# A change to a kernel

A Trainium2 kernel in raw Bass. Each change is traced through the code before it is run; then its result is given, and at the end why.

## The inputs

The reference program's inputs, by name, type and shape:

~~~text
x: float32 [4, 512, 512]
cond_2048: float32 [4, 512]
fside_BxSx1_0: float32 [4, 512, 1]
L0_cond_ada_w: float32 [512, 3072]
L0_cond_ada_b: float32 [3072]
L0_cond_qkv_w: float32 [512, 6144]
L0_cond_qkv_b: float32 [6144]
L0_cond_out_w: float32 [2048, 512]
L0_cond_out_b: float32 [512]
L0_cond_ffn_w1: float32 [512, 2048]
L0_cond_ffn_b1: float32 [2048]
L0_cond_ffn_w2: float32 [2048, 512]
L0_cond_ffn_b2: float32 [512]
L1_cond_b: float32 [512]
L2_cond_coupling: float32 [512, 512]
L2_cond_bias: float32 [512]
~~~

## The kernel

This version passes the check below. Parts that the changes do not touch are left out, as marked.

~~~python
import concourse.bass as bass
from concourse import mybir
from contextlib import ExitStack
F32 = mybir.dt.float32
I32 = mybir.dt.int32
BF16 = mybir.dt.bfloat16
F32R = mybir.dt.float32r
ACT = mybir.ActivationFunctionType
ALU = mybir.AluOpType
AX = mybir.AxisListType
P = 128
B, T, D = 4, 512, 512
TC, DC = T // P, D // P
NTILE = B * TC
HEADS, DH = 16, 128
INNER = HEADS * DH
MLP = 2048
MC = MLP // P
QSCALE = DH ** -0.5
LN_EPS = 1e-6
# ... lines 21 to 27 stand in the diff
        self.nc, self.ends = nc, {}
        def sb(name, shape, dt=F32):
            tensor = ctx.enter_context(nc.sbuf_tensor(name, shape, dt))
            self.ends[name] = nc.sbuf_base
            return tensor
        self.tok = sb("tok", [P, NTILE, D])
        self.acc = sb("acc", [P, NTILE, D])
        self.feat = sb("feat", [P, DC, B, T])
        self.gate = sb("gate", [P, 2, B, D])
        self.work = sb("work", [P, 22400])
        self.ident = sb("ident", [P, P])
        self.sel = sb("sel", [B, B, P])
        self.condT = sb("condT", [P, DC, B])
        self.adaT = sb("adaT", [P, 4, DC, B])
        self.out_b = sb("out_b", [P, D])
        self.b2 = sb("b2", [P, D])
        self.vecT = sb("vecT", [P, VECS])
        self.b1T = self.vecT[:, 0:MC]
        self.emb_s = self.vecT[:, MC:MC + NTILE]
        self.convbT = self.vecT[:, 32:32 + DC]
        self.cbiasT = self.vecT[:, 36:36 + DC]
        self.qkv_bT = self.vecT[:, 40:40 + 3 * HEADS].rearrange("p (t h) -> p t h", t=3)
        self.stats = sb("stats", [P, NTILE, 6])
        self.mv = sb("mv", [P, NTILE, 2])
        self.rstd = sb("rstd", [P, 2, NTILE])
        self.small = sb("small", [P, 64])
        self.psum = [ctx.enter_context(nc.psum_tensor(f"bank{i}", [P, 512], F32)) for i in range(8)]
        self.const_ready = ctx.enter_context(nc.semaphore("const_ready"))
        self.vec_loaded = ctx.enter_context(nc.semaphore("vec_loaded"))
        self.vecT_ready = ctx.enter_context(nc.semaphore("vecT_ready"))
        self.x_reloaded = [ctx.enter_context(nc.semaphore(f"x_reloaded{b}")) for b in range(B)]
        self.w1_loaded = ctx.enter_context(nc.semaphore("w1_loaded"))
        self.coupling_loaded = ctx.enter_context(nc.semaphore("coupling_loaded"))
    def rounded(self, name, within, start, shape):
        n = 1
        for k in within.shape[1:]:
            n *= k
        first = self.ends[within.name] - 4 * (n - start)
        return self.nc.alloc_sbuf_tensor_at(name, [P] + shape, F32R, offset=first)
    def cut(self, start, shape):
        n = 1
        for s in shape:
            n *= s
        flat = self.work[:, start:start + n]
        if len(shape) == 1:
            return flat
        names = "abc"[:len(shape)]
        return flat.rearrange(f"p ({' '.join(names)}) -> p {' '.join(names)}",
                              **{k: v for k, v in zip(names, shape)})
def layernorm_engines(nc, ctx, mem, block_name, src, shift, norm, cond_ready):
    def sem(name):
        return ctx.enter_context(nc.semaphore(f"{block_name}_{name}"))
    stat, var_ready, std_ready, norm_ready, turned, act_out, dve_out = (
        sem(n) for n in ("stat", "var_ready", "std_ready", "norm_ready", "turned", "act_out", "dve_out"))
    bank = mem.psum[4:8]
    def dve(e, src_ready):
        for b in range(B):
            src_ready(e, b)
            tiles = range(b * TC, (b + 1) * TC)
            for t in tiles:
                e.bn_stats(mem.stats[:, t], src[:, t]).then_inc(stat, 1)
            for n, t in enumerate(tiles):
                e.wait_ge(stat, (2 * b) * TC + n + 1)
                e.bn_aggr(mem.mv[:, t], mem.stats[:, t]).then_inc(stat, 1)
            e.wait_ge(stat, (2 * b + 2) * TC)
            e.tensor_scalar(mem.rstd[:, 0, b * TC:(b + 1) * TC], mem.mv[:, b * TC:(b + 1) * TC, 1],
                            LN_EPS, None, ALU.add).then_inc(var_ready, 1)
            e.wait_ge(std_ready, 2 * b + 1)
# ... lines 96 to 100 left out
            for n, t in enumerate(tiles):
                e.tensor_scalar(norm[:, b % 2, n], src[:, t], mem.mv[:, t, 0:1],
                                mem.rstd[:, 1, t:t + 1], ALU.subtract, ALU.mult).then_inc(norm_ready, 1)
            cond_ready(e)
            for c in (1, 3):
                e.wait_ge(turned, DC * b + c + 1)
                e.tensor_scalar(mem.feat[:, c, b], bank[c][:, :], mem.adaT[:, shift + 1, c, b:b + 1],
                                mem.adaT[:, shift, c, b:b + 1], ALU.mult, ALU.add).then_inc(dve_out, 1)
    def act(e):
        for b in range(B):
# ... lines 111 to 114 left out
            for c in (0, 2):
                e.wait_ge(turned, DC * b + c + 1)
                e.activation(mem.feat[:, c, b], bank[c][:, :], ACT.Identity,
                             bias=mem.adaT[:, shift, c, b:b + 1],
                             scale=mem.adaT[:, shift + 1, c, b:b + 1]).then_inc(act_out, 1)
    def pe(e):
        for b in range(B):
            e.wait_ge(norm_ready, TC * (b + 1))
            for c in range(DC):
                if b >= 1:
                    e.wait_ge(act_out if c % 2 == 0 else dve_out, 2 * (b - 1) + c // 2 + 1)
                for n in range(TC):
                    last = e.transpose(bank[c][:, n * P:(n + 1) * P], norm[:, b % 2, n, c * P:(c + 1) * P],
                                       mem.ident[:, :])
                last.then_inc(turned, 1)
    return dve, act, pe, turned, act_out, dve_out
def prepare(nc, mem, a):
# ... lines 132 to 135 left out
    ada_b, cond = rows[:, 0:6 * D], rows[:, 6 * D:7 * D]
    vec_rows = mem.cut(19456, [P])[0:VECS]
    with ExitStack() as ctx:
        def sem(name):
            return ctx.enter_context(nc.semaphore(name))
        x_loaded = [sem(f"x_loaded{b}") for b in range(B)]
        w_loaded = [sem(f"ada_w_loaded{n}") for n in range(6)]
        cond_loaded, adab_loaded, zeroed = sem("cond_loaded"), sem("adab_loaded"), sem("zeroed")
        rows_loaded, rows_turned = sem("rows_loaded"), sem("rows_turned")
        cond_turned, condT_ready = sem("cond_turned"), sem("condT_ready")
        ada_done, ada_ready, ada_turned, adaT_ready = (sem(n) for n in ("ada_done", "ada_ready", "ada_turned", "adaT_ready"))
        gate_done, gate_ready = sem("gate_done"), sem("gate_ready")
        turned_bank, bank = mem.psum[2], mem.psum
# ... lines 149 to 154 left out
        def _(e):
            e.dma_start(cond, a["cond"]).then_inc(cond_loaded, 16)
# ... lines 157 to 170 left out
        def _(e):
# ... lines 172 to 174 left out
            e.affine_select(out=mem.ident[:, :], in_=mem.ident[:, :], compare_op=ALU.not_equal, fill=1.0,
                            base=0, pattern=[[-1, P]], channel_multiplier=1).then_inc(mem.const_ready, 1)
            e.affine_select(out=mem.sel[:, :, :], in_=mem.sel[:, :, :], compare_op=ALU.not_equal, fill=1.0,
                            base=0, pattern=[[-1, B], [0, P]], channel_multiplier=1).then_inc(mem.const_ready, 1)
        @block.scalar
        def _(e):
# ... lines 181 to 184 left out
            for k in range(2):
                for b in range(B):
                    e.wait_ge(gate_done, k * B + b + 1)
                    e.activation(mem.gate[:, k, b], bank[b % 2][:, :], ACT.Copy).then_inc(gate_ready, 1)
        @block.tensor
        def _(e):
            e.wait_ge(mem.const_ready, 2)
            e.wait_ge(cond_loaded, 16)
            for c in range(DC):
                last = e.transpose(turned_bank[:, c * B:(c + 1) * B], cond[:, c * P:(c + 1) * P], mem.ident[0:B, 0:B])
            last.then_inc(cond_turned, 1)
            e.wait_ge(rows_loaded, 80)
            e.transpose(bank[3][:, 256:256 + VECS], vec_rows, mem.ident[0:VECS, 0:VECS]).then_inc(rows_turned, 1)
            e.wait_ge(condT_ready, 1)
            for n in range(6):
# ... lines 200 to 202 left out
                for c in range(DC):
                    last = e.matmul(bank[n % 2][0:B, :], mem.condT[:, c], ada_w[:, c, n * D:(n + 1) * D],
                                    start=(c == 0), stop=(c == DC - 1))
                last.then_inc(ada_done, 1)
            e.wait_ge(ada_ready, 6)
            for i, part in enumerate(PARTS):
                for c in range(DC):
                    at = part * D + c * P
                    last = e.transpose(bank[3][:, (i * DC + c) * B:(i * DC + c + 1) * B], ada[:, at:at + P],
                                       mem.ident[0:B, 0:B])
            last.then_inc(ada_turned, 1)
            ln_pe(e)
            for k, part in enumerate((2, 5)):
                for b in range(B):
                    if k * B + b >= 2:
                        e.wait_ge(gate_ready, k * B + b - 1)
                    e.matmul(bank[b % 2][:, :], mem.sel[:, b, :], ada[:, part * D:(part + 1) * D],
                             start=True, stop=True).then_inc(gate_done, 1)
        @block.vector
        def _(e):
# ... lines 223 to 225 left out
            e.tensor_copy(mem.vecT[:, :], bank[3][:, 256:256 + VECS]).then_inc(mem.vecT_ready, 1)
            e.wait_ge(adab_loaded, 16)
            for n in range(6):
                e.wait_ge(ada_done, n + 1)
                e.tensor_tensor(ada[:, n * D:(n + 1) * D], bank[n % 2][0:B, :], ada_b[:, n * D:(n + 1) * D],
                                ALU.add).then_inc(ada_ready, 1)
            e.wait_ge(ada_turned, 1)
            for i in range(4):
                part = bank[3][:, i * DC * B:(i + 1) * DC * B]
                e.tensor_scalar(mem.adaT[:, i].rearrange("p c b -> p (c b)"), part, float(i % 2), None,
                                ALU.add).then_inc(adaT_ready, 1)
            ln_dve(e, lambda e, b: e.wait_ge(x_loaded[b], 16))
def attention(nc, mem, a):
# ... lines 239 to 252 left out
    q, k = parts("q", T), parts("k", T)
    v_raw = place(T)
    v = parts("v", TC * DH)
    probs = place(TC, T)
    probsT = parts("probsT", TC, T)
    oT = parts("oT", T)
# ... lines 259 to 268 left out
    feat_hi = mem.rounded("feat_hi", mem.tok, 0, [DC, B, T])
    feat_lo = mem.rounded("feat_lo", mem.feat, 0, [DC, B, T])
# ... lines 271 to 275 left out
    with ExitStack() as ctx:
        def sem(name):
            return ctx.enter_context(nc.semaphore(name))
        w_loaded = [sem(f"head_loaded{i}") for i in range(2)]
        scale_set, w_scaled, w_rounded = sem("scale_set"), sem("w_scaled"), sem("w_rounded")
        w_split = [sem(f"head_split{i}") for i in range(2)]
        feat_rounded, x_reloaded = sem("feat_rounded"), mem.x_reloaded
        feat_split = [sem(f"feat_split{b}") for b in range(B)]
        acc_done, bias_scaled, bias_ready = sem("acc_done"), sem("bias_scaled"), sem("bias_ready")
        qkv_done, qk_hi, qkv_ready = sem("qkv_done"), sem("qk_hi"), sem("qkv_ready")
        score_done, max_ready, exp_ready, inv_ready = (
            sem(n) for n in ("score_done", "max_ready", "exp_ready", "inv_ready"))
        v_turned, v_hi, v_ready, p_turned, pT_hi, pT_ready = (
            sem(n) for n in ("v_turned", "v_hi", "v_ready", "p_turned", "pT_hi", "pT_ready"))
        o_done, oT_hi, oT_ready, proj_done = sem("o_done"), sem("oT_hi"), sem("oT_ready"), sem("proj_done")
        bank_qkv, bank_s, bank_o = mem.psum[0:2], mem.psum[2:4], mem.psum[6:8]
        turned_bank = [mem.psum[5], mem.psum[4]] + bank_s
# ... lines 293 to 319 left out
        def _(e):
            def split(i, count, g):
                e.wait_ge(w_loaded[i], 64 * (g + 1))
                wq = w_raw[i].rearrange("p (k t d) -> p k t d", k=DC, t=3)[:, :, 0]
                e.tensor_tensor(wq, wq, scale, ALU.mult).then_inc(w_scaled, 1)
                e.wait_ge(w_scaled, count + 1)
                e.tensor_tensor(w_hi[i][:, :], w_raw[i], ones, ALU.mult).then_inc(w_rounded, 1)
                e.tensor_tensor(ow_hi[i][:, :], ow_raw[i], ones[:, 0:D], ALU.mult).then_inc(w_rounded, 1)
                e.wait_ge(w_rounded, 2 * count + 2)
                e.tensor_tensor(w_lo[i][:, :], w_raw[i], w_hi[i][:, :], ALU.subtract).then_inc(w_split[i], 1)
                e.tensor_tensor(ow_lo[i][:, :], ow_raw[i], ow_hi[i][:, :], ALU.subtract).then_inc(w_split[i], 1)
# ... lines 331 to 334 left out
            for b in (2, 3):
                e.wait_ge(feat_rounded, b + 1)
                e.tensor_tensor(feat_lo[:, :, b], mem.feat[:, :, b], feat_hi[:, :, b], ALU.subtract).then_inc(feat_split[b], 1)
# ... lines 338 to 345 left out
        def pe_qkv(e, g, u, first):
# ... lines 347 to 349 left out
            if first and u < B:
                e.wait_ge(feat_split[b], 1)
            for t in range(3):
                m = n + t
                if not (first and m < 2):
                    e.wait_ge(qkv_ready, 3 * UNITS * g + m - 1)
                for c in range(DC):
                    last = pe_three(e, bank_qkv[m % 2][:, :], (chunk(w_hi[i], c, t), chunk(w_lo[i], c, t)),
                                    (feat_hi[:, c, b], feat_lo[:, c, b]), c == 0, c == DC - 1)
                last.then_inc(qkv_done, 1)
        def pe_project(e, g, u, t, first):
            i, U, m = (u // B) % 2, UNITS * g + u, 5 * u + 1 + t
            if t == 0:
                e.wait_ge(oT_ready, U + 1)
                if not first:
                    e.wait_ge(acc_done, TC * U)
            elif t >= 2:
                e.wait_ge(acc_done, TC * U + t - 1)
            tile = slice(t * P, (t + 1) * P)
            pe_three(e, bank_o[m % 2][:, :], (oT[0][:, tile], oT[1][:, tile]), (ow_hi[i][:, :], ow_lo[i][:, :]),
                     True, True).then_inc(proj_done, 1)
        def pe_pair(e, g, first=False, final=False):
            for u in range(UNITS):
                start = first and u == 0
                U = UNITS * g + u
                if start:
                    pe_qkv(e, g, 0, first)
                e.wait_ge(qkv_ready, 3 * U + 2)
                for t in range(TC):
                    if not (start and t < 2):
                        e.wait_ge(exp_ready, TC * U + t - 1)
                    tile = slice(t * P, (t + 1) * P)
                    pe_three(e, bank_s[t % 2][:, :], (q[0][:, tile], q[1][:, tile]), (k[0][:, :], k[1][:, :]), True, True).then_inc(score_done, 1)
                    if t == 1:
# ... lines 384 to 386 left out
                        for s in range(TC):
                            last = e.transpose(turned_bank[1][:, s * P:(s + 1) * P], v_raw[:, s * P:(s + 1) * P], mem.ident[:, :])
                        last.then_inc(v_turned, 1)
                    if t % 2 == 1 and not start:
                        for n in (t - 1, t):
                            pe_project(e, g, u - 1, n, first and u == 1)
                if not (final and u == UNITS - 1):
                    pe_qkv(e, g, u + 1, first)
                e.wait_ge(exp_ready, TC * U + TC)
                for s in range(TC):
                    if s == 1:
                        e.wait_ge(v_ready, U + 1)
                    for t in range(TC):
                        last = e.transpose(turned_bank[s][:, t * P:(t + 1) * P], probs[:, t, s * P:(s + 1) * P],
                                           mem.ident[:, :])
                    last.then_inc(p_turned, 1)
                if not start:
                    e.wait_ge(acc_done, TC * U - 1)
                for s in range(TC):
                    e.wait_ge(pT_ready, TC * U + s + 1)
                    keys = slice(s * DH, (s + 1) * DH)
                    last = pe_three(e, bank_o[(5 * u) % 2][:, :], (v[0][:, keys], v[1][:, keys]),
                                    (probsT[0][:, s], probsT[1][:, s]), s == 0, s == TC - 1)
                last.then_inc(o_done, 1)
# ... lines 411 to 414 left out
        def _(e):
            pe_pair(e, 0, first=True)
# ... lines 417 to 431 left out
        def act_pair(e, g, first=False, final=False):
            for u in range(UNITS):
                U = UNITS * g + u
                start = first and u == 0
                if start:
                    act_qkv(e, g, 0)
                for t in range(TC):
                    e.wait_ge(max_ready, TC * U + t + 1)
                    if t == 0 and not start:
                        e.wait_ge(p_turned, TC * U)
                        if not (first and u == 1):
# ... lines 443 to 459 left out
        def _(e):
# ... lines 461 to 463 left out
            act_pair(e, 0, first=True)
# ... lines 465 to 467 left out
        def dve_rest(e, out, bank, hi):
            return e.tensor_tensor(out, bank[:, :], hi, ALU.subtract)
        def dve_qk(e, g, u):
            i, U = (u // B) % 2, UNITS * g + u
            for t in range(2):
                e.wait_ge(qk_hi, 2 * U + t + 1)
                hi, lo = (q, k)[t]
                e.scalar_tensor_tensor(out=lo[:, :], in0=bank_qkv[(3 * u + t) % 2][:, :], scalar=pair_bias[:, t, i:i + 1],
                                       in1=hi[:, :], op0=ALU.add, op1=ALU.subtract).then_inc(qkv_ready, 1)
                if t == 0:
                    e.wait_ge(qkv_ready, 3 * U + 1)
        def dve_bias(e, i, head):
            e.tensor_scalar(pair_bias[:, :, i:i + 1], mem.qkv_bT[:, :, bass.ds(head, 1)], 0.0, None, ALU.add).then_inc(bias_ready, 1)
        def dve_project(e, g, u, tiles, first):
            b, U = u % B, UNITS * g + u
            for t in tiles:
                e.wait_ge(proj_done, TC * U + t + 1)
                tile = mem.acc[:, b * TC + t]
                e.scalar_tensor_tensor(out=tile, in0=bank_o[(5 * u + 1 + t) % 2][:, :], scalar=rinv[:, t:t + 1],
                                       in1=mem.out_b[:, :] if first and u < B else tile,
                                       op0=ALU.mult, op1=ALU.add).then_inc(acc_done, 1)
        def dve_pair(e, g, first=False, final=False):
            for u in range(UNITS):
                U = UNITS * g + u
                start = first and u == 0
                if start:
                    dve_qk(e, g, 0)
                for t in range(TC):
# ... lines 496 to 499 left out
                    if t % 2 == 1 and not start:
                        dve_project(e, g, u - 1, (t - 1, t), first)
# ... lines 502 to 506 left out
                if u == 0:
                    if not first:
                        e.wait_ge(qkv_ready, 3 * U)
                        dve_bias(e, 1, 2 * g + 1)
                elif u == B and not final:
# ... lines 512 to 514 left out
                dve_rest(e, v[1][:, :], turned_bank[1], v[0][:, :]).then_inc(v_ready, 1)
# ... lines 516 to 522 left out
            if final:
                dve_project(e, g, UNITS - 1, range(TC), first)
        @block.vector
        def _(e):
            for b in (0, 1):
                e.wait_ge(feat_rounded, b + 1)
                e.tensor_tensor(feat_lo[:, :, b], mem.feat[:, :, b], feat_hi[:, :, b], ALU.subtract).then_inc(feat_split[b], 1)
            e.tensor_scalar(mem.qkv_bT[:, 0], mem.qkv_bT[:, 0], QSCALE, None, ALU.mult).then_inc(bias_scaled, 1)
# ... lines 531 to 535 left out
            dve_pair(e, 0, first=True)
# ... lines 537 to 539 left out
def feed_forward(nc, mem, a):
    w1 = mem.cut(13952, [DC, MLP])
    w2 = mem.cut(0, [MC, D])
    hT = [mem.cut(8192 + i * T, [T]) for i in range(2)]
    norm = mem.work[:, 9216:9216 + 2 * TC * D].rearrange("p (r t d) -> p r t d", r=2, t=TC)
    ffn = [mem.cut(9216 + i * D, [D]) for i in range(TC)]
    with ExitStack() as ctx:
        def sem(name):
            return ctx.enter_context(nc.semaphore(name))
        w2_loaded, gated, resid = sem("w2_loaded"), sem("gated"), sem("resid")
        h_done, hT_ready, y_done, y_out, gated_ffn, x_added = (
            sem(n) for n in ("h_done", "hT_ready", "y_done", "y_out", "gated_ffn", "x_added"))
        ffn_added = sem("ffn_added")
        ln_dve, ln_act, ln_pe, turned, act_out, dve_out = layernorm_engines(nc, ctx, mem, "ln2", mem.acc, 2, norm, lambda e: None)
        bank_h, bank_y = mem.psum[0:2], mem.psum[4:8]
# ... lines 555 to 559 left out
        def _(e):
            for t in range(NTILE):
                e.wait_ge(resid, t + 1)
                e.tensor_tensor(mem.tok[:, t], mem.tok[:, t], mem.acc[:, t], ALU.add).then_inc(x_added, 1)
        @block.tensor
        def _(e):
# ... lines 566 to 570 left out
            def batch(b):
                def hidden(m):
                    if m >= 2:
                        e.wait_ge(hT_ready, MC * b + m - 1)
                    for c in range(DC):
                        last = e.matmul(bank_h[m % 2][:, :], w1[:, c, m * P:(m + 1) * P],
                                        mem.feat[:, c, bass.ds(b, 1)].rearrange("p o t -> p (o t)"),
                                        start=(c == 0), stop=(c == DC - 1))
                    last.then_inc(h_done, 1)
                hidden(0)
                for m in range(MC):
# ... lines 582 to 584 left out
                    for t in range(TC):
                        if m == 0 and t == 0 and not isinstance(b, int):
                            e.wait_ge(y_out, TC * b)
                        last = e.matmul(bank_y[t][:, :], hT[m % 2][:, t * P:(t + 1) * P], w2[:, m],
                                        start=(m == 0), stop=(m == MC - 1))
                    last.then_inc(y_done, 1)
# ... lines 591 to 604 left out
        def _(e):
            def gate_residual(e, b):
                for t in range(b * TC, (b + 1) * TC):
                    e.tensor_tensor(mem.acc[:, t], mem.acc[:, t], mem.gate[:, 0, b], ALU.mult).then_inc(gated, 1)
                e.wait_ge(mem.x_reloaded[b], 16)
                for t in range(b * TC, (b + 1) * TC):
                    e.wait_ge(gated, t + 1)
                    e.tensor_tensor(mem.acc[:, t], mem.acc[:, t], mem.tok[:, t], ALU.add).then_inc(resid, 1)
# ... lines 613 to 616 left out
            def batch(b):
# ... lines 618 to 620 left out
                for t in range(TC):
                    e.tensor_tensor(ffn[t], bank_y[t][:, :], mem.b2[:, :], ALU.add).then_inc(y_out, 1)
                gate = mem.gate[:, 1, bass.ds(b, 1)].rearrange("p o d -> p (o d)")
                for t in range(TC):
                    e.wait_ge(y_out, TC * b + t + 1)
                    e.tensor_tensor(ffn[t], ffn[t], gate, ALU.mult).then_inc(gated_ffn, 1)
                for t in range(TC):
                    e.wait_ge(gated_ffn, TC * b + t + 1)
                    tile = mem.tok[:, bass.ds(TC * b + t, 1)].rearrange("p o d -> p (o d)")
                    e.tensor_tensor(tile, tile, ffn[t], ALU.add).then_inc(ffn_added, 1)
            batch(0)
            with e.Fori(1, B) as b:
                batch(b)
def convolution(nc, mem, a):
    coupling = mem.cut(0, [DC, D])
    couplingT = mem.cut(2048, [DC, D])
    with ExitStack() as ctx:
        def sem(name):
            return ctx.enter_context(nc.semaphore(name))
        turned, copied, tap, tap1 = sem("x_turned"), sem("x_copied"), sem("tap"), sem("tap_first")
        c_turned = sem("coupling_turned")
        bank = mem.psum[0:4]
        block = ctx.enter_context(nc.Block())
        @block.sync
        def _(e):
            e.dma_start(coupling, a["coupling"].rearrange("(c p) n -> p c n", p=P)).then_inc(mem.coupling_loaded, 16)
        @block.tensor
        def _(e):
            n = 0
            for b in range(B):
                for c in range(DC):
                    if n >= 4:
                        e.wait_ge(tap, n - 3)
                    for t in range(TC):
                        last = e.transpose(bank[n % 4][:, t * P:(t + 1) * P], mem.tok[:, b * TC + t, c * P:(c + 1) * P],
                                           mem.ident[:, :])
                    last.then_inc(turned, 1)
                    n += 1
            e.wait_ge(mem.coupling_loaded, 16)
            for c in range(DC):
                for r in range(DC):
                    last = e.transpose(mem.psum[4 + c][:, r * P:(r + 1) * P], coupling[:, r, c * P:(c + 1) * P],
                                       mem.ident[:, :])
                last.then_inc(c_turned, 1)
        @block.scalar
        def _(e):
            for n in range(B * DC):
                b, c = n // DC, n % DC
                e.wait_ge(turned, n + 1)
                e.activation(mem.feat[:, c, b], bank[n % 4][:, :], ACT.Identity,
                             bias=mem.convbT[:, c:c + 1]).then_inc(copied, 1)
            for c in range(DC):
                e.wait_ge(c_turned, c + 1)
                e.activation(couplingT[:, c], mem.psum[4 + c][:, :], ACT.Copy).then_inc(copied, 1)
        @block.vector
        def _(e):
            for n in range(B * DC):
                b, c = n // DC, n % DC
                x = bank[n % 4]
                e.wait_ge(copied, n + 1)
                for back in range(B):
                    if back:
                        e.wait_ge(tap1, n * (B - 1) + back)
                    out = mem.feat[:, c, b, back:]
                    e.scalar_tensor_tensor(out=out, in0=x[:, 0:T - back], scalar=mem.condT[:, c, B - 1 - back:B - back],
                                           in1=out, op0=ALU.mult, op1=ALU.add).then_inc(tap if back == B - 1 else tap1, 1)
def coupled_scan(nc, mem, a):
    N = DC * B
    QT = P // 4
    couplingT = mem.cut(2048, [DC, D])
    at = [4096]
    def state(n=N):
        at[0] += n
        return mem.cut(at[0] - n, [n])
    q, q2, q3, q4, q_new = (state() for _ in range(5))
    p, p2, p3, p4, p_new = (state() for _ in range(5))
    v = [state() for _ in range(4)]
    dq = [state() for _ in range(3)]
# ... lines 699 to 706 stand in the diff
    Q, PP = [q, q2, q3, q4], [p, p2, p3, p4]
# ... lines 708 to 757 stand in the diff
                    if i == 3:
                        e.wait_ge(v_ready, 4 * t + 4)
# ... lines 760 to 780 stand in the diff
                return x[:, :, bass.ds(t, 1)].rearrange("p n o -> p (n o)")
            def step(t, first=False, last=False):
                before = 0 if first else OPS * t - 1
                done = {}
                count = [0]
                def signal(name, instruction):
                    count[0] += 1
                    done[name] = count[0]
# ... lines 789 to 855 stand in the diff
    def place(*shape):
        n = 1
        for k in shape:
            n *= k
        at[0] += n
        return mem.cut(at[0] - n, list(shape))
    ones, before = place(P), place(P)
    eq, rank, one_row = place(NTILE, D), place(2, D), place(D)
    nmax, rsum, rinv = place(NTILE), place(NTILE), place(NTILE)
    count, bit_value, left = (place(B) for _ in range(3))
    candidate, found, bit, taken, next_bit = (place(B).bitcast(I32) for _ in range(5))
    ones16 = place(P).bitcast(BF16)[:, 0:P]
    unused = [place(D) for _ in range(B)]
    mask = [mem.cut(2 * P + b * TC * D // 2, [TC * D // 2]).bitcast(BF16) for b in range(B)]
    row_count, row_before, offset = place(NTILE), place(NTILE), place(NTILE)
    emb_t = mem.gate[:, 0]
    with ExitStack() as ctx:
        def sem(name):
            return ctx.enter_context(nc.semaphore(name))
        emb_loaded, const, turned, copied, max_ready, exp_ready, inv_ready, soft, prod, adj_ready = (
            sem(n) for n in ("emb_loaded", "topk_const", "x4_turned", "x4_copied", "row_max", "row_exp", "row_inv",
                             "row_soft", "adj_product", "adj_ready"))
        mask_ready, summed, counted, chosen = sem("mask_ready"), sem("summed"), sem("counted"), sem("chosen")
        tie, tie_sum, ranked, picked, masked, stored = (
            sem(n) for n in ("tie", "tie_sum", "ranked", "picked", "masked", "stored"))
        bank = mem.psum[0:4]
        block = ctx.enter_context(nc.Block())
        BITS = 31
        STEPS = BITS + 2
        @block.sync
        def _(e):
            for b in range(B):
                e.dma_start(emb_t[:, b], a["cond"][b:b + 1].broadcast_to((P, D))).then_inc(emb_loaded, 16)
            y = a["out"].rearrange("b (t p) d -> b p t d", p=P)
            for b in range(B):
                e.wait_ge(masked, TC * (b + 1))
                e.dma_start(y[b], mem.tok[:, b * TC:(b + 1) * TC]).then_inc(stored, 16)
            e.wait_ge(stored, 16 * B)
        @block.gpsimd
        def _(e):
            e.memset(ones, 1.0).then_inc(const, 1)
            e.memset(ones16, 1.0).then_inc(const, 1)
            e.memset(before, 1.0).then_inc(const, 1)
            e.wait_ge(const, 3)
            e.affine_select(out=before, in_=before, compare_op=ALU.is_gt, fill=0.0, base=0,
                            pattern=[[1, P]], channel_multiplier=-1).then_inc(const, 1)
            for n in range(NTILE):
                t = n % TC
                e.wait_ge(prod, n + 1)
                diag = mem.acc[:, n, t * P:(t + 1) * P]
                e.affine_select(out=diag, in_=diag, compare_op=ALU.not_equal, fill=-3.0e38, base=0,
                                pattern=[[-1, P]], channel_multiplier=1).then_inc(adj_ready, 1)
            for n in range(NTILE):
                e.wait_ge(picked, n + 1)
                e.tensor_tensor(mem.tok[:, n], mem.tok[:, n], eq[:, n], ALU.add).then_inc(masked, 1)
        @block.tensor
        def _(e):
            for n in range(NTILE):
                b, t = n // TC, n % TC
                if n >= 4:
                    e.wait_ge(copied, n - 3)
                for c in range(DC):
                    last = e.transpose(bank[n % 4][:, c * P:(c + 1) * P], mem.feat[:, c, b, t * P:(t + 1) * P],
                                       mem.ident[:, :])
                last.then_inc(turned, 1)
            e.wait_ge(const, 4)
            def sum_masks(step, first=False):
                for b in range(B):
                    if not first:
                        e.wait_ge(counted, B * (step - 1) + b + 1)
                    e.wait_ge(mask_ready, B * step + b + 1)
                    for t in range(TC):
                        last = e.matmul(mem.psum[b][:, :], ones16, mask[b][:, t * D:(t + 1) * D],
                                        start=(t == 0), stop=(t == TC - 1))
                    last.then_inc(summed, 1)
            sum_masks(0, first=True)
# ... lines 932 to 934 left out
            e.matmul(mem.psum[5][:, 0:NTILE], before, row_count, start=True, stop=False)
            e.matmul(mem.psum[5][:, 0:NTILE], ones, row_before, start=False, stop=True).then_inc(tie_sum, 1)
        @block.scalar
        def _(e):
            e.preload_act_table(ACT.Exp)
            for n in range(NTILE + 1):
                if n < NTILE:
                    e.wait_ge(turned, n + 1)
                    e.activation(mem.tok[:, n], bank[n % 4][:, :], ACT.Copy).then_inc(copied, 1)
# ... lines 944 to 947 left out
            with e.Fori(0, STEPS) as step:
                for b in range(B):
                    e.wait_ge(summed, B * step + b + 1)
                    e.activation(unused[b], mem.psum[b][:, :], ACT.Copy, accum_out=count[:, b:b + 1]).then_inc(counted, 1)
        @block.vector
        def _(e):
            e.wait_ge(emb_loaded, 16 * B)
            def weigh(n):
# ... lines 956 to 959 left out
                e.tensor_scalar(mem.acc[:, n], mem.acc[:, n], rinv[:, n:n + 1], T ** -0.5, ALU.mult, ALU.mult).then_inc(soft, 1)
                e.wait_ge(soft, n + 1)
                e.scalar_tensor_tensor(out=mem.acc[:, n], in0=emb_t[:, b], scalar=mem.emb_s[:, n:n + 1],
                                       in1=mem.acc[:, n], op0=ALU.mult, op1=ALU.mult).then_inc(prod, 1)
# ... lines 964 to 987 left out
            chain(e.tensor_scalar(found, count, float(TOPK), -1.0, ALU.is_lt, ALU.mult))
# ... lines 989 to 993 left out
            with e.Fori(1, BITS) as k:
                done = [0]
                def link(instruction):
                    instruction.then_inc(chosen, 1)
                    done[0] += 1
                def need(n):
                    e.wait_ge(chosen, CHAIN * k + (head - CHAIN) + n)
                link(e.tensor_scalar(bit, bit, 1, None, ALU.logical_shift_right))
                need(1)
                for g in range(2):
                    pair = slice(2 * g, 2 * g + 2)
                    link(e.tensor_tensor(next_bit[:, pair], found[:, pair], bit[:, pair], ALU.bitwise_xor))
                for g in range(2):
                    pair = slice(2 * g, 2 * g + 2)
                    e.wait_ge(counted, B * k + 2 * g + 2)
                    link(e.scalar_tensor_tensor(out=taken[:, pair], in0=count[:, pair], scalar=float(TOPK),
                                                in1=bit_value[:, pair], op0=ALU.is_ge, op1=ALU.mult))
                    need(done[0])
                    link(e.tensor_tensor(candidate[:, pair], next_bit[:, pair], taken[:, pair], ALU.bitwise_xor))
                    link(e.tensor_tensor(found[:, pair], found[:, pair], taken[:, pair], ALU.bitwise_xor))
                    if g == 1:
                        link(e.tensor_scalar(bit_value, bit_value, 0.5, None, ALU.mult))
                        need(done[0])
                    else:
                        need(done[0] - 1)
                    compare_candidate(g)
                assert done[0] == CHAIN
            steps[0] = head + CHAIN * (BITS - 1)
            e.wait_ge(counted, B * (BITS + 1))
            chain(e.scalar_tensor_tensor(out=taken, in0=count, scalar=float(TOPK), in1=bit_value,
                                         op0=ALU.is_ge, op1=ALU.mult))
# ... lines 1025 to 1029 left out
            chain(e.tensor_scalar(left, count, -1.0, float(TOPK), ALU.mult, ALU.add))
            for n in range(NTILE):
                b = n // TC
                last = e.tensor_scalar(eq[:, n], mem.acc[:, n], threshold[:, b:b + 1], None, ALU.is_equal, ALU.add,
                                       accum_out=row_count[:, n:n + 1])
            chain(last)
            rows, sums = (r.rearrange("p (b t) -> p t b", b=B) for r in (row_count, row_before))
            chain(e.memset(sums[:, 0], 0.0))
            for t in range(1, TC):
                e.tensor_tensor(sums[:, t], sums[:, t - 1], rows[:, t - 1], ALU.add).then_inc(tie, 1)
                e.wait_ge(tie, t)
            e.wait_ge(tie_sum, 1)
            chain(e.tensor_copy(offset, mem.psum[5][:, 0:NTILE]))
            for n in range(NTILE):
                b = n // TC
                e.tensor_tensor_scan(rank[:, n % 2], one_row, eq[:, n], offset[:, n:n + 1], ALU.mult, ALU.add).then_inc(ranked, 1)
                e.wait_ge(ranked, 2 * n + 1)
                e.scalar_tensor_tensor(out=eq[:, n], in0=rank[:, n % 2], scalar=left[:, b:b + 1], in1=eq[:, n],
                                       op0=ALU.is_le, op1=ALU.mult).then_inc(ranked, 1)
                e.wait_ge(ranked, 2 * n + 2)
                e.scalar_tensor_tensor(out=eq[:, n], in0=mem.acc[:, n], scalar=threshold[:, b:b + 1], in1=eq[:, n],
                                       op0=ALU.is_gt, op1=ALU.add).then_inc(picked, 1)
INPUTS = {"x": "x", "cond": "cond_2048", "fside": "fside_BxSx1_0", "ada_w": "L0_cond_ada_w", "ada_b": "L0_cond_ada_b",
# ... lines 1053 to 1057 left out
        mem = Memory(nc, ctx)
# ... lines 1059 to 1064 left out
def kernel(**inputs):
# ... lines 1066 to 1074 left out
    a["out"] = nc.dram_tensor("out", (B, T, D), F32, kind="ExternalOutput").ap()
# ... lines 1076 to 1078 left out
~~~

## The check

Each version is built for the chip and then run in the instruction-level simulator with its race detector on. The run must end, and the outputs must be finite and agree with the reference within bounds. A version can fail by a data race, a semaphore race, a deadlock, NaN or inf, wrong values, a read of memory that it has not written, or a refusal by the build. The simulator fills memory that was never written with NaN and refuses most reads of bytes that still belong to an earlier tile.

## Change 1, to the kernel above

~~~diff
--- before.py
+++ after.py
@@ -21,7 +21,7 @@
 TOPK = 5120
 H_STEP, EPSILON, ALPHA, BETA, CLAMP = 0.01, 0.08, 0.7, 0.8, 20.0
 P_SHIFT = ALPHA / BETA
-KEEP_WARM = 8
+KEEP_WARM = 4
 VECS = MC + NTILE + 2 * DC + 3 * HEADS
 class Memory:
     def __init__(self, nc, ctx):
@@ -699,8 +699,9 @@
     square, cubic, drive, bias, dq_sum, v_mid, v_ends, v_sum, lessp0, lessp, lead_dq = (
         state() for _ in range(11))
     lead, base, partial = ([state() for _ in range(2)] for _ in range(3))
-    tanh_q = state()
-    back = [state(P) for _ in range(2)]
+    tanh_q = [state() for _ in range(2)]
+    back = [state(P // 2) for _ in range(2)]
+    HALF = [slice(h * N // 2, (h + 1) * N // 2) for h in range(2)]
     idle = mem.cut(at[0], [P]).bitcast(BF16)[:, 0:P]
     x = mem.feat[:, :, :, :].rearrange("p c b t -> p (c b) t")
     C = [H_STEP / 2, H_STEP / 2, H_STEP, H_STEP / 6]
@@ -708,50 +709,57 @@
     with ExitStack() as ctx:
         def sem(name):
             return ctx.enter_context(nc.semaphore(name))
-        set_up, vec, q_ready, q_clipped, v_ready, p_ready, square_ready, lessp_ready = (
-            sem(n) for n in ("scan_set_up", "vec", "q_ready", "q_clipped", "v_ready", "p_ready", "square_ready",
-                             "lessp_ready"))
+        set_up, vec, q_ready, q_clipped, v_ready, p_ready, lessp_ready = (
+            sem(n) for n in ("scan_set_up", "vec", "q_ready", "q_clipped", "v_ready", "p_ready", "lessp_ready"))
         tanh_ready, m_ready, dq_ready, v_mid_ready, v_ends_ready = (
             sem(n) for n in ("tanh_ready", "m_ready", "dq_ready", "v_mid_ready", "v_ends_ready"))
         STEPS = 6
         assert (T - 2) % STEPS == 0
+        bank = [mem.psum[0:2], mem.psum[2:4]]
         block = ctx.enter_context(nc.Block())
         @block.scalar
         def _(e):
             e.preload_act_table(ACT.Tanh)
             with e.Fori(0, T) as t:
                 for i in range(4):
-                    e.wait_ge(q_ready, 4 * t + i + 1)
-                    e.activation(tanh_q, Q[i] if i else q_new, ACT.Tanh).then_inc(tanh_ready, 1)
+                    for h in range(2):
+                        e.wait_ge(q_ready, 8 * t + 2 * i + h + 1)
+                        e.activation(tanh_q[i % 2][:, HALF[h]], (Q[i] if i else q_new)[:, HALF[h]],
+                                     ACT.Tanh).then_inc(tanh_ready, 1)
         @block.tensor
         def _(e):
-            e.wait_ge(set_up, 4 + B)
+            e.wait_ge(set_up, 6 + B)
+            def share(i, half, chunks):
+                for c in chunks:
+                    for j in range(4):
+                        cols = couplingT[:, c].rearrange("p (s j k) -> p j s k", s=DC, j=4)[:, j, 2 * half:2 * half + 2]
+                        last = e.matmul(bank[i % 2][half][QT * j:QT * j + B, 0:P // 2],
+                                        tanh_q[i % 2][:, B * c:B * c + B], cols,
+                                        start=(c == 0), stop=(c == DC - 1), tile_position=(0, QT * j))
+                return last
             with e.Fori(0, T) as t:
                 for i in range(4):
-                    e.wait_ge(tanh_ready, 4 * t + i + 1)
-                    for c in range(DC):
-                        for j in range(4):
-                            cols = couplingT[:, c].rearrange("p (s j k) -> p j s k", s=DC, j=4)[:, j]
-                            last = e.matmul(mem.psum[i % 2][QT * j:QT * j + B, 0:P], tanh_q[:, B * c:B * c + B], cols,
-                                            start=(c == 0), stop=(c == DC - 1), tile_position=(0, QT * j))
-                    last.then_inc(m_ready, 1)
+                    e.wait_ge(tanh_ready, 8 * t + 2 * i + 1)
+                    share(i, 0, (0, 1))
+                    share(i, 1, (0,))
+                    e.wait_ge(tanh_ready, 8 * t + 2 * i + 2)
+                    share(i, 0, (2, 3)).then_inc(m_ready, 1)
+                    share(i, 1, (1, 2, 3)).then_inc(m_ready, 1)
                     for _ in range(KEEP_WARM):
-                        e.matmul(mem.psum[2][:, 0:P], idle, idle, start=True, stop=True)
+                        e.matmul(mem.psum[4][:, 0:P], idle, idle, start=True, stop=True)
         @block.gpsimd
         def _(e):
-            e.wait_ge(set_up, 5 + B)
+            e.wait_ge(set_up, 7 + B)
             with e.Fori(0, T) as t:
                 for i in range(4):
-                    if i == 0:
-                        e.wait_ge(q_clipped, t + 1)
-                    else:
-                        e.wait_ge(q_ready, 4 * t + i + 1)
-                    e.tensor_tensor(square, Q[i], Q[i], ALU.mult).then_inc(square_ready, 1)
+                    if i > 0:
+                        e.wait_ge(q_ready, 8 * t + 2 * i + 2)
+                        if i == 1:
+                            e.wait_ge(q_clipped, t + 1)
+                        e.tensor_tensor(dq[i - 1], Q[i], q, ALU.subtract).then_inc(dq_ready, 1)
                     if i < 3:
                         e.wait_ge(p_ready, 3 * t + i + 1)
                         e.tensor_tensor(lessp, drive, PP[i + 1], ALU.subtract).then_inc(lessp_ready, 1)
-                    if i > 0:
-                        e.tensor_tensor(dq[i - 1], Q[i], q, ALU.subtract).then_inc(dq_ready, 1)
                     if i == 2:
                         e.wait_ge(v_ready, 4 * t + 3)
                         e.tensor_tensor(v_mid, v[1], v[2], ALU.add).then_inc(v_mid_ready, 1)
@@ -760,21 +768,23 @@
                         e.tensor_tensor(v_ends, v[0], v[3], ALU.add).then_inc(v_ends_ready, 1)
         @block.vector
         def _(e):
-            e.memset(mem.psum[0][:, 0:P], 0.0).then_inc(set_up, 1)
-            e.memset(mem.psum[1][:, 0:P], 0.0).then_inc(set_up, 1)
+            for n in range(4):
+                e.memset(mem.psum[n][:, 0:P // 2], 0.0).then_inc(set_up, 1)
             e.memset(idle, 0.0).then_inc(set_up, 1)
             cond = mem.condT[:, :, :].rearrange("p c b -> p (c b)")
             e.tensor_scalar(p, cond, -P_SHIFT, None, ALU.add).then_inc(set_up, 1)
             for b in range(B):
                 e.tensor_scalar(bias.rearrange("p (c b) -> p c b", b=B)[:, :, b], mem.cbiasT, -P_SHIFT, None,
                                 ALU.add).then_inc(set_up, 1)
-            e.wait_ge(set_up, 4 + B)
-            e.tensor_copy(q_new, cond).then_inc(q_ready, 1)
+            e.wait_ge(set_up, 6 + B)
+            e.tensor_copy(q_new, cond).then_inc(q_ready, 2)
             e.tensor_tensor(drive, x[:, :, 0], bias, ALU.add).then_inc(set_up, 1)
             e.tensor_copy(q, cond).then_inc(q_clipped, 1)
-            e.wait_ge(set_up, 5 + B)
+            e.wait_ge(set_up, 7 + B)
+            e.tensor_tensor(lessp0, drive, p, ALU.subtract).then_inc(set_up, 1)
+            e.wait_ge(set_up, 8 + B)
             e.wait_ge(q_clipped, 1)
-            OPS = 29
+            OPS = 37
             def fma(out, in0, scalar, in1, op1=ALU.add):
                 return e.scalar_tensor_tensor(out=out, in0=in0, scalar=scalar, in1=in1, op0=ALU.mult, op1=op1)
             def x_at(t):
@@ -789,67 +799,94 @@
                     instruction.then_inc(vec, 1)
                 def need(*names):
                     e.wait_ge(vec, before + max(done[n] for n in names))
+                def half(i, h, beside):
+                    e.wait_ge(m_ready, 8 * t + 2 * i + h + 1)
+                    signal("back", e.transpose(back[h], bank[i % 2][h][:, 0:P // 2]))
+                    back_at = done["back"]
+                    beside()
+                    done["back"] = back_at
+                    need("back", "base")
+                    coupled = back[h].rearrange("p (c r) -> p c r", c=DC // 2)[:, :, 0:B]
+                    to = Q[i + 1] if i < 3 else q_new
+                    fma(to[:, HALF[h]].rearrange("p (c b) -> p c b", b=B), coupled, C[i],
+                        base[i % 2][:, HALF[h]].rearrange("p (c b) -> p c b", b=B)).then_inc(q_ready, 1)
+                def nothing():
+                    pass
                 for i in range(4):
                     qi, pi, c, even = Q[i], PP[i], C[i], i % 2
-                    fma(v[i], pi, -BETA, qi).then_inc(v_ready, 1)
-                    if i == 0:
-                        signal("lessp0", e.tensor_tensor(lessp0, drive, p, ALU.subtract))
-                    if i < 3:
+                    def p_stage():
                         e.wait_ge(v_ready, 4 * t + i + 1)
                         fma(PP[i + 1], v[i], c * EPSILON, p).then_inc(p_ready, 1)
+                    def next_lead():
+                        e.wait_ge(lessp_ready, 3 * t + i + 1)
+                        signal(f"lead{i + 1}", fma(lead[1 - even], lessp, C[i + 1], q))
                     if i == 0:
-                        need("lessp0")
-                        signal("lead0", fma(lead[0], lessp0, c, q))
-                    e.wait_ge(square_ready, 4 * t + i + 1)
+                        if not first:
+                            e.wait_ge(q_ready, 8 * t + 2)
+                            e.tensor_scalar(q, q_new, CLAMP, -CLAMP, ALU.min, ALU.max).then_inc(q_clipped, 1)
+                        e.wait_ge(q_clipped, t + 1)
+                    signal("square", e.tensor_tensor(square, qi, qi, ALU.mult))
+                    if i == 0:
+                        signal("lead0", fma(lead[0], q, c, q))
+                    elif i < 3:
+                        signal("partial", fma(partial[even], qi, c, lead[even]))
+                    else:
+                        signal("partial3", fma(partial[0], qi, c, lead_dq))
+                    if i > 0:
+                        fma(v[i], pi, -BETA, qi).then_inc(v_ready, 1)
+                    need("square")
                     signal("cubic", fma(cubic, square, -1 / 3, qi, ALU.mult))
-                    if i < 3:
-                        need(f"lead{i}")
-                        signal("partial", fma(partial[even], qi, c, lead[even]))
-                    if i == 1 and not first:
-                        signal("trace", e.tensor_tensor(x_at(t - 1), x_at(t - 1), q, ALU.add))
+                    if i == 0:
+                        need("lead0")
+                        signal("partial", fma(partial[0], lessp0, c, lead[0]))
+                        fma(v[0], p, -BETA, q).then_inc(v_ready, 1)
+                    elif i < 3:
+                        p_stage()
                     if i < 3:
                         need("partial", "cubic")
                         signal("base", fma(base[even], cubic, c, partial[even]))
-                        e.wait_ge(lessp_ready, 3 * t + i + 1)
-                        signal(f"lead{i + 1}", fma(lead[1 - even], lessp, C[i + 1], q))
-                    if i == 2:
-                        e.wait_ge(dq_ready, 3 * t + 2)
-                        signal("dq_sum", fma(dq_sum, dq[1], 2.0, dq[0]))
-                        need("dq_sum", "lead3")
-                        signal("lead_dq", fma(lead_dq, dq_sum, 1 / 3, lead[1]))
-                    if i == 3:
-                        need("lead_dq")
-                        signal("partial3", fma(partial[0], qi, c, lead_dq))
+                        half(i, 0, p_stage if i == 0 else next_lead)
+                        if i == 1 and not first:
+                            signal("trace", e.tensor_tensor(x_at(t - 1), x_at(t - 1), q, ALU.add))
+                        if i == 2:
+                            e.wait_ge(dq_ready, 3 * t + 2)
+                            signal("dq_sum", fma(dq_sum, dq[1], 2.0, dq[0]))
+                        def lead_with_dq():
+                            need("dq_sum", "lead3")
+                            signal("lead_dq", fma(lead_dq, dq_sum, 1 / 3, lead[1]))
+                        half(i, 1, (next_lead, nothing, lead_with_dq)[i])
+                    else:
+                        e.wait_ge(dq_ready, 3 * t + 3)
+                        signal("partial", fma(partial[1], dq[2], 1 / 3, partial[0]))
+                        need("partial")
+                        signal("base", fma(base[1], cubic, c, partial[1]))
+                        def sum_v():
+                            e.wait_ge(v_mid_ready, t + 1)
+                            e.wait_ge(v_ends_ready, t + 1)
+                            signal("v_sum", fma(v_sum, v_mid, 2.0, v_ends))
                         if not last:
                             signal("drive", e.tensor_tensor(drive, x_at(t + 1), bias, ALU.add))
-                        need("partial3", "cubic")
-                        signal("partial", fma(partial[1], cubic, c, partial[0]))
-                        e.wait_ge(v_mid_ready, t + 1)
-                        e.wait_ge(v_ends_ready, t + 1)
-                        signal("v_sum", fma(v_sum, v_mid, 2.0, v_ends))
-                        need("partial")
-                        e.wait_ge(dq_ready, 3 * t + 3)
-                        signal("base", fma(base[1], dq[2], 1 / 3, partial[1]))
+                        half(3, 0, sum_v)
                         need("v_sum")
                         signal("p_new", fma(p_new, v_sum, C[3] * EPSILON, p))
-                        need("p_new")
-                        signal("p", e.tensor_scalar(p, p_new, CLAMP - P_SHIFT, -CLAMP - P_SHIFT, ALU.min, ALU.max))
-                    e.wait_ge(m_ready, 4 * t + i + 1)
-                    signal("back", e.transpose(back[even], mem.psum[even][:, 0:P]))
-                    need("back", "base")
-                    coupled = back[even].rearrange("p (c r) -> p c r", c=DC)[:, :, 0:B]
-                    to = Q[i + 1] if i < 3 else q_new
-                    fma(to.rearrange("p (c b) -> p c b", c=DC), coupled, c,
-                        base[even].rearrange("p (c b) -> p c b", c=DC)).then_inc(q_ready, 1)
-                    e.wait_ge(q_ready, 4 * t + i + 2)
-                e.tensor_scalar(q, q_new, CLAMP, -CLAMP, ALU.min, ALU.max).then_inc(q_clipped, 1)
-                e.wait_ge(q_clipped, t + 2)
+                        def clip_p():
+                            need("p_new")
+                            signal("p", e.tensor_scalar(p, p_new, CLAMP - P_SHIFT, -CLAMP - P_SHIFT, ALU.min, ALU.max))
+                        half(3, 1, clip_p)
+                        if not last:
+                            need("p", "drive")
+                            signal("lessp0", e.tensor_tensor(lessp0, drive, p, ALU.subtract))
+                    if i < 3:
+                        e.wait_ge(q_ready, 8 * t + 2 * i + 4)
                 assert last or count[0] == OPS - first, count
             step(0, first=True)
             with e.Fori(0, (T - 2) // STEPS) as k:
                 for n in range(STEPS):
                     step(k * STEPS + (1 + n))
             step(T - 1, last=True)
+            e.wait_ge(q_ready, 8 * T + 2)
+            e.tensor_scalar(q, q_new, CLAMP, -CLAMP, ALU.min, ALU.max).then_inc(q_clipped, 1)
+            e.wait_ge(q_clipped, T + 1)
             e.tensor_tensor(x_at(T - 1), x_at(T - 1), q, ALU.add).then_inc(vec, 1)
 def top_k(nc, mem, a):
     at = [0]
~~~

### Trace

1. The diff in order.
- `KEEP_WARM` 8 to 4.
- `tanh_q` becomes two buffers, `back` two of 64 columns; `HALF` is columns 0:8 and 8:16 of N = 16.
- `square_ready` goes; `bank` pairs PSUM 0,1 and 2,3.
- Scalar: two half tanh per stage, on `q_ready` 8t+2i+h+1.
- Tensor: `share` over two banks, two `m_ready` per stage; warm matmuls move to bank 4.
- GpSimd: `square` leaves, `dq` goes before `lessp`.
- Vector: four memsets, `q_ready` starts at 2, `lessp0` moves to set-up and to the end of each step, `OPS` 37, `half`, the stages reordered, the clip of `q` moved to the next step.

2. Set-up counts. Four memsets, `idle`, `p` and B biases give 6+B, which tensor awaits. `drive` makes 7+B, awaited by GpSimd; `lessp0` makes 8+B, awaited by vector before `step(0)`. All increments come from vector in order. Scratch growth is one state of 16 columns, less 128 columns of `back`: a net shrink.

3. Does `OPS` match? Stage 0: square, lead0, cubic, partial, base, back, back, lead1 = 8. Stage 1: square, partial, cubic, base, back, lead2, trace, back = 8. Stage 2: square, partial, cubic, base, back, lead3, dq_sum, back, lead_dq = 9. Stage 3: square, partial3, cubic, partial, base, drive, back, v_sum, p_new, back, p, lessp0 = 12. The sum is 37; the first step has 36. `before` is 36 at t=1 and 73 at t=2, so the counts agree.

4. `q_ready` runs: 2 at the start, 8 per step. At t=0 scalar needs 1 and 2 for stage 0, 3 and 4 for stage 1. Vector waits 8t+2i+4: 4, 6, 8. At t=1 the clip waits 10, which stage 3 of t=0 reaches. At the end 8T+2 is reached. `m_ready` needs 8t+2i+h+1; tensor gives two per stage, half 0 first. No cycle shows: `half(i, 0)` needs only tanh of stage i, already fed by both halves of stage i-1.

5. Can tensor and vector meet in a PSUM bank? In stage i, vector reads `bank[i % 2][0]` after the first `m_ready`, while tensor goes on in `bank[i % 2][1]`, another bank. Tensor enters stage i+1 after the first-half tanh, into `bank[(i+1) % 2]`, whose last reads were in stage i-1, ahead of the `q_ready` that fed the tanh. Warm matmuls are in bank 4 alone. The two accumulation groups open together are in different banks, and within one bank the four `j` groups are in different quadrants, which the Trainium skill's PSUM page calls independent. Closed.

6. Shapes. `cols` is [P, 2, 32], so output is [4, 64] at partition 32j. The 32-block transpose gives `back[32j+k, 32s+b]`, and `"p (c r) -> p c r"` with c = 2 picks chunk 2·half+s, columns 8h to 8h+8. That agrees with `HALF[h]`. `tanh_q[i % 2]` columns 0:8 hold chunks 0 and 1, the ones used after the first wait. Its reuse two stages on is behind `m_ready`, `back` and `q_ready`.

7. GpSimd. `dq[0]` waits `q_ready` 8t+4 and `q_clipped` t+1. `q` is rewritten at step t+1, after vector has waited `dq_ready` 3t+3. `lessp` waits `p_ready`, and vector reads of the previous `lessp` come before the `p_stage` that gives it. `drive` is rewritten in stage 3 after `lessp_ready` 3t+3. Closed.

8. Vector reads of its own results. The pattern is a wait for each: `need("square")` before `cubic`, `need("lead0")` before stage 0's `partial`, `v_ready` before `p_stage`, `need("dq_sum", "lead3")` before `lead_dq`, `need("p", "drive")` before `lessp0`. `lead1` is signalled after its `back`; is it covered in stage 1? The wait `q_ready` 8t+4 is for a later vector instruction, and that queue is strict FIFO, as top_k's `chain(last)` after sixteen scalars also uses. Covered; `lead_dq` likewise by `q_ready` 8t+8.

9. Stage 3, same test. The order is: `signal("square", ...)`; `signal("partial3", fma(partial[0], qi, c, lead_dq))`; `v[3]` with `v_ready`; `need("square")`; `cubic`; `e.wait_ge(dq_ready, 3 * t + 3)`; `signal("partial", fma(partial[1], dq[2], 1 / 3, partial[0]))`. The last reads `partial[0]`, written by `partial3`. The old code had `need("partial3", "cubic")` before its reader; that line is removed.

10. Does another wait cover it? At t=0, stages 0 to 2 give 8 + 7 + 9 = 24 signals, so square is 25, partial3 26, cubic 27. `need("square")` waits for `vec` 25, one short of partial3. `dq_ready` 3 comes from GpSimd's stage 3 `dq`, which waits only `q_ready` 8, incremented before partial3 is issued; GpSimd's wait on `v_ready` 4t+4 stands after that `dq`. The next wait on `vec`, `need("partial")`, comes after the read. At t=1 the numbers shift by 36 and the gap is the same; so at T-1.

11. Does queue order suffice? The Trainium skill's VectorE page says DRAIN does not make a same-engine read-after-write safe. It also reports that one intervening operation removed the stale value when measured, and here `v[3]` and `cubic` stand between. That is an observation on values, not an ordering: the kernel waits even across several intervening instructions, as `bn_aggr` does on `stat` after four `bn_stats`. Nothing orders write and read of `partial[0]` for a detector that goes by semaphores.

12. Remaining places. `v_sum` waits both GpSimd sums and `p_new` needs it; `clip_p` needs `p_new`; the final trace follows `q_clipped` T+1. Algebra: stage 0 gives q + c·q + c·lessp0 + c·cubic, as before; stage 3 adds the same terms in another order.

13. Weighing. Counts, banks and shapes hold. The one fault found is the unordered read of `partial[0]` in stage 3, present in every step on every schedule from t=0. Values would probably be right, so the race detector is expected to report first. The doubt left is whether it counts same-queue distance as order.

Verdict before the run: it fails with a data race (chance of passing: 17 in 100).

### Result

The version failed with a data race.

~~~text
RaceCondition: Single-core race (core 0)
READ(work) without proper synchronization with prior op WRITE(work) which is DVE instruction #1443, but this READ is only synchronized with DVE instructions through #1442.
Prior Instruction I-7190 : DVE TensorScalarPtr out=[dt.float32@work_set+4608:[[22400, 128], [1, 16]]] in=[dt.float32@work_set+4144:[[22400, 128], [1, 16]], 0.0016666666666666668, dt.float32@work_set+4528:[[22400, 128], [1, 16]]] op0=AluOpType.mult reverse0=False op1=AluOpType.add reverse1=False apply_transpose=False is_tensor_scalar_addr=False is_scalar_tensor_tensor=True is_tensor_tensor_scan=False negate_second_output=False  update:S[vec]++1
Current Instruction I-7195 : DVE TensorScalarPtr wait:S[dq_ready]>=3 out=[dt.float32@work_set+4624:[[22400, 128], [1, 16]]] in=[dt.float32@work_set+4352:[[22400, 128], [1, 16]], 0.3333333333333333, dt.float32@work_set+4608:[[22400, 128], [1, 16]]] op0=AluOpType.mult reverse0=False op1=AluOpType.add reverse1=False apply_transpose=False is_tensor_scalar_addr=False is_scalar_tensor_tensor=True is_tensor_tensor_scan=False negate_second_output=False  update:S[vec]++1
~~~

## Trying a fix

Step 9 found this fault. DVE #1443, I-7190, is `partial3` writing `partial[0]` at `work_set+4608`; I-7195 reads it behind only `dq_ready>=3`, synchronized through #1442, the `square`. The reader needs a wait on `vec` that counts `partial3`, placed ahead of it.

~~~diff
--- before.py
+++ after.py
@@ -857,4 +857,5 @@
                         half(i, 1, (next_lead, nothing, lead_with_dq)[i])
                     else:
+                        need("partial3")
                         e.wait_ge(dq_ready, 3 * t + 3)
                         signal("partial", fma(partial[1], dq[2], 1 / 3, partial[0]))
~~~

`need("partial3")` waits for `vec` 26 at t=0, the increment of the write itself, so the read of `partial[0]` is ordered in every step. It adds no increment, so `OPS` stays 37, and it waits only on an instruction already issued, so no cycle arises. The reads of `lead`, `v`, `PP` and `lessp0` recount as covered by later waits. What remains is a fault in left-out lines, or rounding in the reordered sums over 512 steps. Chance of passing: 88 in 100.

The patched version passed the check.

The run confirms that the added wait for `partial3` removes the fault and that no second fault shows in the simulator; the patched version was not run on a chip. The patch cures the fault with the order the read needs and no more. It gives up only the freedom of the second `partial` to start before `partial3` has completed; the rest of the change stays.

## Why change 1 failed

The rule that decides is that a same-engine read-after-write on VectorE needs a wait that covers the producer (on its own increment, on that of a later compute instruction in the same queue, or on one that another engine makes after such a wait) or an explicit drain between the two. The Trainium skill's VectorE page says that DRAIN does not make such a read safe. Before the change, `need("partial3", "cubic")` supplied that wait.

On a chip (not run), harm is unlikely: that page measured that one intervening DVE operation removes the stale read, and `v[3]` and cubic intervene here. This is a measurement of other pairs, not a guarantee.

The trace in hindsight. The verdict was right. Steps 9 and 10 decided it: the removed `need`, then 25 against 26. A false statement, in step 10: "At t=1 the numbers shift by 36". The first step lacks `trace`, so square in stage 3 at t=1 is 36 + 8 + 8 + 9 + 1 = 62, a shift of 37; the one-short gap stands. Step 4's "needs only tanh of stage i" was too narrow: in stages 1 to 3 `half(i, 0)` also runs `next_lead` or `sum_v`, which wait on GpSimd; those GpSimd operations need only earlier vector increments, so no cycle follows. The failing run settles step 13's doubt: queue distance with two operations between does not count as order for the checker. No step rested on left-out lines, beyond step 8's aside on `chain`, whose definition is not printed. Steps 3 to 8 and 12 named no second fault; the patched version leaves what they cover unchanged and passed.

To carry over. When one engine's operations are reordered and a `need` on several names is dropped, recount for each moved reader whether the last awaited value includes its producer; for a producer on the reader's own engine, a wait on another engine's semaphore counts only if the increment it awaits came after a wait, direct or through further engines, that covers the producer.
